# A change to a kernel

A Trainium2 kernel in raw Bass. Each change is traced through the code before it is run; then its result is given, and at the end why.

## The inputs

From the reference program:

~~~python
kernel_name = 'mk_flamingo_gated_d2_seqx_r8_46c3a9'
~~~

The reference program's inputs, by name, type and shape:

~~~text
x: float32 [16, 128, 256]
ctx_2048: float32 [16, 128, 256]
mask_Bx1x2048_fk1: float32 [16, 1, 256]
g_xattn: float32 [2]
g_ffn: float32 [2]
L0_xattn_Wq: float32 [128, 128]
L0_xattn_bq: float32 [128]
L0_xattn_Wk: float32 [128, 128]
L0_xattn_bk: float32 [128]
L0_xattn_Wv: float32 [128, 128]
L0_xattn_bv: float32 [128]
L0_ffn_gate_w: float32 [1024, 256]
L0_ffn_gate_b: float32 [1024]
L0_ffn_val_w: float32 [1024, 256]
L0_ffn_val_b: float32 [1024]
L0_ffn_out_w: float32 [256, 1024]
L0_ffn_out_b: float32 [256]
L1_xattn_q_w: float32 [256, 2048]
L1_xattn_q_b: float32 [2048]
L1_xattn_k_w: float32 [256, 2048]
L1_xattn_k_b: float32 [2048]
L1_xattn_v_w: float32 [256, 2048]
L1_xattn_v_b: float32 [2048]
L1_xattn_ki_w: float32 [256, 2048]
L1_xattn_ki_b: float32 [2048]
L1_xattn_vi_w: float32 [256, 2048]
L1_xattn_vi_b: float32 [2048]
L1_xattn_o_w: float32 [2048, 256]
L1_xattn_o_b: float32 [256]
L1_xattn_nq_s: float32 [2048]
L1_xattn_nkt_s: float32 [2048]
L1_xattn_nki_s: float32 [2048]
L1_ffn_positions: int32 [2, 128]
L1_ffn_ln1_w: float32 [256]
L1_ffn_ln2_w: float32 [256]
L1_ffn_q_w: float32 [3072, 256]
L1_ffn_kv_w: float32 [4160, 256]
L1_ffn_o_w: float32 [256, 2048]
L1_ffn_gate_w: float32 [16, 256]
L1_ffn_w1: float32 [16, 352, 256]
L1_ffn_w2: float32 [16, 256, 176]
L1_ffn_sh_gu_w: float32 [704, 256]
L1_ffn_sh_down_w: float32 [256, 352]
~~~

## The kernel

This version passes the check below. Parts that the changes do not touch are left out, as marked.

~~~python
import numpy as np
from contextlib import ExitStack
import concourse.bass as bass
from concourse import mybir
from concourse.bass import ds
F32 = mybir.dt.float32
F32R = mybir.dt.float32r
BF16 = mybir.dt.bfloat16
ALU = mybir.AluOpType
ACT = mybir.ActivationFunctionType
AX = mybir.AxisListType
P = 128
BATCHES, TOKENS, DIM = 16, 128, 256
KT = DIM // P
NEG = 1.0e6
A_HEADS, A_HD = 16, 8
# ... lines 17 to 21 left out
class Scope:
# ... lines 23 to 31 left out
    def ps(self, name, shape, dt=F32):
# ... lines 33 to 62 left out
A_LAG = 24
# ... lines 64 to 89 left out
def attend_channels(nc, res, io, gate, work):
    x_sb, ident = res["x"], res["ident"]
    with ExitStack() as stack:
# ... lines 93 to 125 left out
        mx = s.sb("mx", [P, 2, 2, A_HEADS])
# ... lines 127 to 132 left out
        num, den = (wraw[:, 512 * k:512 * k + 512].rearrange("p (b n) -> p b n", b=2) for k in range(2))
        rden = s.sb("rden", [P, DIM])
        add = s.sb("add", [P, DIM])
# ... lines 136 to 163 left out
        ALL = BATCHES * U
# ... lines 165 to 176 left out
        LAST = ALL + 2 - A_LAG
# ... lines 178 to 232 left out
        with nc.Block() as block:
            @block.sync
            def _(sp):
# ... lines 236 to 241 left out
                sp.dma_start(g[:, :], gate.broadcast_to([P, 1])).then_inc(ld_g, 16)
# ... lines 243 to 249 left out
                sp.dma_start(tm[:, rest, :].rearrange("p b n -> p (b n)"),
                             io["mask"][:, FIRST * DIM:].broadcast_to([P, (BATCHES - FIRST) * DIM])).then_inc(ld_m[1], 16)
# ... lines 252 to 258 left out
                def gather(b):
# ... lines 260 to 269 left out
                    if b < BATCHES - 1:
                        sp.dma_start(den[:, p, :], heads[p, 1]).then_inc(moved[p], 16)
# ... lines 272 to 282 left out
            def _(pool):
# ... lines 284 to 296 left out
                def rest_x(b):
                    pool.wait_ge(xm_ready, b + 1)
                    after(pool, q_psum, 2 * (b - 1))
                    pool.tensor_copy(xh[:, b % 2, :], xm[:, b % 2, :]).then_inc(xh_ready, 1)
                    pool.wait_ge(xh_ready, b + 1)
                    pool.tensor_tensor(xl[:, b % 2, :], xm[:, b % 2, :], xh[:, b % 2, :].bitcast(F32), ALU.subtract)\
                        .then_inc(xl_ready, 1)
# ... lines 304 to 345 left out
            def _(act):
# ... lines 347 to 350 left out
                act.dma_start(tm[:, lo, :].rearrange("p b n -> p (b n)"),
                              io["mask"][:, 0:FIRST * DIM].broadcast_to([P, FIRST * DIM])).then_inc(ld_m[0], 16)
# ... lines 353 to 431 left out
                act.dma_start(den[:, p, :], heads[p, 1]).then_inc(moved[p], 16)
            @block.tensor
            def _(pe):
# ... lines 435 to 506 left out
                def weigh(b, j):
                    pe.wait_ge(prob_ready, U * b + A_SLOTS * (j + 1))
                    o = out_bank(b, j // 2)
                    if j == 0:
                        pe.wait_ge(v_ready, b + 1)
                    if j % 2 == 0 and o is not out:
                        pe.wait_ge(k_stack, 2 * BATCHES)
                        pe.wait_ge(v_ready, BATCHES)
                    if j % 2 == 0 and o is out:
                        after(pe, out_copied, 2 * b + j // 2 if b < BATCHES - 1 else 2 * b - 1)
                    for t in range(2):
                        for v in range(A_SLOTS):
                            r = (v + 2) % A_SLOTS
                            mm = pe.matmul(o[A_ROWS * r:A_ROWS * r + A_ROWS, j % 2, :],
                                           vT[:, b % A_BUFS, t, A_TILES * r + j, :],
                                           prob[:, (U * b + A_SLOTS * j + v) % PR, t, :], start=(t == 0), stop=(t == 1),
                                           skip_group_check=True)
                    mm.then_inc(out_psum, 1)
# ... lines 525 to 547 left out
            def _(dve):
# ... lines 549 to 571 left out
                dve.tensor_tensor(wl[:, :], wraw[:, :], wh[:, :].bitcast(F32), ALU.subtract).then_inc(w_lo, 1)
# ... lines 573 to 595 left out
                def invert(b, k):
# ... lines 597 to 599 left out
                    dve.reciprocal(rden[:, c], den[:, b % 2, c]).then_inc(rden_ready, 1)
# ... lines 601 to 631 left out
def bit_linear_ffn(nc, res, gate_w, val_w, out_w, bias, bias_part, out_b, gate, blank_rows, work):
# ... lines 633 to 638 left out
    with ExitStack() as stack:
# ... lines 640 to 657 left out
        gw = s.sb("gw", [P, 3])
# ... lines 659 to 691 left out
        xT_ps = s.ps("xT", [P, KT, P], BF16)
# ... lines 693 to 718 left out
        with nc.Block() as block:
            @block.sync
            def _(sp):
# ... lines 722 to 725 left out
                sp.dma_start(g[:, :], gate.broadcast_to([P, 1])).then_inc(ld_b, 16)
                sp.dma_start(obb[:, :], out_b.broadcast_to([P, DIM])).then_inc(ld_b, 16)
# ... lines 728 to 968 left out
            def _(dve):
# ... lines 970 to 978 left out
                def bias_sums():
# ... lines 980 to 984 left out
                    dve.tensor_reduce(bsum[:, :], bsq[:, :, :], AX.X, ALU.add).then_inc(bsum_ready, 1)
                def gram_low(i):
                    dve.wait_ge(gram_hi, i + 1)
                    dve.tensor_tensor(work.low(i // KT, i % KT), g_bank[i][:, 0:GW],
                                      work.high(i // KT, i % KT).bitcast(F32), ALU.subtract).then_inc(gram_lo, 1)
# ... lines 990 to 992 left out
                def normalise(k):
                    a, b = PARTS[k]
                    dve.wait_ge(rstd_ready, k + 1)
                    for n in range(a, b):
                        if n == 10:
                            gram_low(2)
                        dve.tensor_scalar(xn[:, n, :], x_sb[:, n, :], mv[:, n, 0:1], rstd[:, n:n + 1],
                                          ALU.subtract, ALU.mult).then_inc(xn_ready, 1)
# ... lines 1001 to 1009 left out
                def scale_rest(k):
# ... lines 1011 to 1013 left out
                    dve.tensor_tensor(sparts[k][:, 1, :], sx[:, a:b], sparts[k][:, 0, :], ALU.subtract).then_inc(s_lo, 1)
                def weight_scale(k):
# ... lines 1016 to 1019 left out
                    dve.reciprocal(rgw[:, k:k + 1], gw[:, k:k + 1]).then_inc(rgw_ready, 1)
                    dve.tensor_scalar(gw127[:, k:k + 1], gw[:, k:k + 1], 1.0 / 127.0, None, ALU.mult).then_inc(w_own, 1)
                def clip_weights(k):
# ... lines 1023 to 1026 left out
                    dve.tensor_scalar(wq[:, k, :], tmp[:, k, :], ROUND, None, ALU.subtract).then_inc(weights_ready, 1)
# ... lines 1028 to 1047 left out
                def hidden(n, c):
                    cols = slice(HALF * c, HALF * c + HALF)
                    if c == 0:
                        dve.wait_ge(sc_ready, part_of(n))
                        after(dve, hr_ready, 2 * (n - 1))
                    dve.wait_ge(silu_ready, 2 * n + c + 1)
                    dve.wait_ge(v_psum, 2 * n + c + 1)
                    dve.scalar_tensor_tensor(h[:, n % 2, cols], gv[2 + c][:, :], sc[:, 1, n:n + 1], gs[:, cols],
                                             ALU.mult, ALU.mult).then_inc(h_ready, 1)
                def largest(n):
                    dve.wait_ge(h_ready, 2 * n + 2)
                    dve.tensor_reduce(gh[:, 0:1], h[:, n % 2, :], AX.X, ALU.max, apply_absolute_value=True).then_inc(gh_own, 1)
# ... lines 1060 to 1065 left out
                def quantise_h(n, c):
# ... lines 1067 to 1069 left out
                    dve.tensor_scalar(hq[:, cols], hr[:, cols], ROUND, 127.0, ALU.subtract, ALU.min).then_inc(hq_ready, 1)
# ... lines 1071 to 1101 left out
                dve.tensor_tensor(gwt[:, :], gw[:, 2:3], tg[:, :], ALU.mult).then_inc(gwt_ready, 1)
# ... lines 1103 to 1121 left out
GB = 4
GROUPS = BATCHES // GB
# ... lines 1124 to 1128 left out
def prepare_text_free(nc, work, x_sb, ident, xn, ctx_sb, own_T, image_T, rqs, nrqs, ob, g, loads, fetch):
    with ExitStack() as stack:
# ... lines 1131 to 1165 left out
        with nc.Block() as block:
# ... lines 1167 to 1209 left out
            def _(act):
# ... lines 1211 to 1217 left out
                def high_x(m):
                    act.wait_ge(turned_psum, m + 1)
                    act.activation(pair_of(own_T, m, 0), turned[m % 2][:, :, :, :].rearrange("p k b t -> p k (b t)"), ACT.Copy)\
                        .then_inc(hi_ready, 1)
# ... lines 1222 to 1292 left out
            def _(dve):
# ... lines 1294 to 1307 left out
                def low_x(m):
                    dve.wait_ge(hi_ready, m + 1)
                    dve.tensor_tensor(pair_of(own_T, m, 1), turned[m % 2][:, :, :, :].rearrange("p k b t -> p k (b t)"),
                                      pair_of(own_T, m, 0).bitcast(F32), ALU.subtract).then_inc(lo_ready, 1)
# ... lines 1312 to 1375 left out
EXPERTS, EXPERT_HID, SHARED_HID, TOPK = 16, 176, 352, 4
# ... lines 1377 to 1382 left out
class EarlyExpertData:
    def __init__(self, nc, gate_w, gu_w, down_w, ln2_w):
# ... lines 1385 to 1403 left out
        top = nc.sbuf_top
        self.spare = top - 256
        self.gw = at("gw", [P, KT, 2, EXPERTS], F32R, top - 256)
# ... lines 1407 to 1436 left out
def attend_tokens(nc, x_sb, ident, image_T, own_T, first, cols, gate, work, rqs, nrqs, ln1, before, early):
    QC = 4 * HD
    scale = float(QHD) ** -0.5
    with ExitStack() as stack:
# ... lines 1441 to 1455 left out
        mx = s.sb("mx", [P, 2, GB])
# ... lines 1457 to 1495 left out
        exp_ready, rsum_ready, prob_ready = (s.sem(n) for n in ("exp_ready", "rsum_ready", "prob_ready"))
# ... lines 1497 to 1512 left out
        PAIRS = BATCHES // 2
# ... lines 1514 to 1556 left out
        with nc.Block() as block:
            @block.sync
            def _(sp):
                sp.dma_start(allb[:, :, :], cols).then_inc(ld_b, 16)
                sp.dma_start(g[:, :], gate.broadcast_to([P, 1])).then_inc(ld_b, 16)
                sp.dma_start(wb, ln1.broadcast_to([P, DIM])).then_inc(ld_n, 16)
                def load(layer, i, part):
                    q = i + QUADS * layer
                    if part == "qk":
                        sp.wait_ge(wqk_lo, q * 4)
                        first.load_qk(sp, layer, i)
                    elif part == "v":
                        sp.wait_ge(wo_lo, q * 4)
                        first.load_v(sp, layer, i)
                    else:
                        sp.wait_ge(wv_lo, q + 1)
                        sp.dma_start(raw_vo[:, :].rearrange("p (h c) -> p h c", h=4), first.w[layer][3][:, ds(i * 4, 4), :])\
                          .then_inc(ld_o, 16)
# ... lines 1575 to 1589 left out
                sp.wait_ge(x_lo, PAIRS)
# ... lines 1591 to 1593 left out
                sp.dma_start(early.ln2[:, :], early.ln2_w.broadcast_to([P, DIM])).then_inc(ld_n, 16)
# ... lines 1595 to 1598 left out
            def _(act):
# ... lines 1600 to 1624 left out
                def copy_k(t, layer, k):
# ... lines 1626 to 1628 left out
                    if layer == 0:
                        ins = act.activation(o, i_, ACT.Identity, bias=bqk[:, 1, k % 4:k % 4 + 1])
                    else:
                        ins = act.activation(o, i_, ACT.Copy)
                    ins.then_inc(k_ready, 1)
                def exponentials(t, layer, k):
                    g_, p = k // 4, k % 2
                    act.wait_ge(nb_ready, t + 1)
                    for b in range(GB):
                        r = GB * g_ + b
                        ins = act.activation(prob[:, p, b, :], prob[:, p, b, :], ACT.Exp, bias=nb[:, p, b:b + 1],
                                             scale=row_scale[layer][:, r:r + 1], accum_out=sums[:, p, b:b + 1])
                    ins.then_inc(exp_ready, 1)
# ... lines 1642 to 1645 left out
                def round_oT(t, layer, k):
                    act.wait_ge(oT_psum, t + 1)
                    after(act, acc_psum, t - 1)
                    if layer == 0:
                        ins = act.activation(oT_h[:, k % 2, :, :], oT_ps[:, :, :], ACT.Identity,
                                             bias=bv[:, k % 4:k % 4 + 1])
                    else:
                        ins = act.activation(oT_h[:, k % 2, :, :], oT_ps[:, :, :], ACT.Copy)
                    ins.then_inc(oT_hi, 1)
# ... lines 1655 to 1661 left out
                def high_x(m):
                    act.wait_ge(turned_psum, m + 1)
                    act.activation(pair_of(own_T, m % 8, 0), turned.rearrange("p k b t -> p k (b t)"), ACT.Copy)\
                        .then_inc(x_hi, 1)
                def high_shared(n):
                    if n == 0:
# ... lines 1668 to 1670 left out
                        act.activation(early.gw[:, :, 0, :], early.raw_g[:, :, :], ACT.Copy).then_inc(gw_hi, 1)
# ... lines 1672 to 1712 left out
            def _(pool):
# ... lines 1714 to 1720 left out
                def split_v(layer, i):
                    pool.wait_ge(wv_hi, i + QUADS * layer + 1)
                    pool.tensor_tensor(wqkv_l[:, 2, :, :], raw_vo[:, :].rearrange("p (k c) -> p k c", k=KT),
                                       wqkv_h[:, 2, :, :].bitcast(F32), ALU.subtract).then_inc(wv_lo, 1)
# ... lines 1725 to 1742 left out
                def low_shared(n):
                    pool.wait_ge(gu_hi, n + 1)
                    if n == 0:
                        pool.wait_ge(gw_hi, 1)
                        pool.tensor_tensor(early.gw[:, :, 1, :], early.raw_g[:, :, :], early.gw[:, :, 0, :].bitcast(F32),
                                           ALU.subtract).then_inc(early_lo, 1)
                    pool.tensor_tensor(early.half_gu(early.gu_l, n), early.half_gu(early.raw_gu, n),
                                       early.half_gu(early.gu_h, n).bitcast(F32), ALU.subtract).then_inc(early_lo, 1)
# ... lines 1751 to 1778 left out
            def _(pe):
# ... lines 1780 to 1793 left out
                def project_v(n, layer, g_, b, turns):
# ... lines 1795 to 1797 left out
                    tok = slice(P * b, P * b + P)
# ... lines 1799 to 1811 left out
                def scores(t, k):
# ... lines 1813 to 1816 left out
                    for b in range(GB):
                        tok = slice(P * b, P * b + P)
# ... lines 1819 to 1826 left out
                def weigh(t, k):
                    g_, h, p = (k // 4) % 4, k % 4, k % 2
                    pe.wait_ge(pT_ready, t + 1)
                    if h == 0:
                        pe.wait_ge(v_ready, t + 4)
                    after(pe, oT_lo, t)
                    c = slice(HD * h, HD * h + HD)
                    for b in range(GB):
                        mm = pe.matmul(oT_ps[:, b, :], v[:, g_ % 2, b, c], pT[:, p, b, :], start=True, stop=True)
                    mm.then_inc(oT_psum, 1)
# ... lines 1837 to 1904 left out
            def _(dve):
# ... lines 1906 to 1912 left out
                def scale_k(i, h):
# ... lines 1914 to 1916 left out
                    for n in range(2):
                        for kt in range(KT):
                            ins = dve.tensor_tensor(raw_qk[:, 1, kt, c], raw_qk[:, 1, kt, c], knorm[:, n, c], ALU.mult)
                            if n == 0:
                                ins.then_inc(half_scaled, 1)
                        if n == 0:
                            dve.wait_ge(half_scaled, i * 8 + 2 * h + 2)
                    ins.then_inc(kw_scaled, 1)
                def split_qk(layer, i, h):
                    dve.wait_ge(wqk_hi, (i + QUADS * layer) * 4 + h + 1)
                    c = slice(HD * h, HD * h + HD)
                    for kt in range(KT):
                        ins = dve.tensor_tensor(wqkv_l[:, 0:2, kt, c], raw_qk[:, :, kt, c],
                                                wqkv_h[:, 0:2, kt, c].bitcast(F32), ALU.subtract)
                    ins.then_inc(wqk_lo, 1)
# ... lines 1932 to 1945 left out
                def copy_q(t, layer, k):
                    dve.wait_ge(qk_psum, 2 * t + 1)
                    after(dve, s_psum, t - 1)
                    if layer == 0:
                        ins = dve.tensor_scalar(qk[:, k % 2, 0, :], qk_ps[0][:, :], bqk[:, 0, k % 4:k % 4 + 1], None,
                                                ALU.add)
                    else:
                        ins = dve.tensor_copy(qk[:, k % 2, 0, :], qk_ps[0][:, :])
                    ins.then_inc(q_ready, 1)
# ... lines 1955 to 1958 left out
                def shift(t, layer, k):
# ... lines 1960 to 1966 left out
                    dve.tensor_reduce(mx[:, p, :], prob[:, p, :, :], AX.X, ALU.max).then_inc(mx_ready, 1)
                    dve.wait_ge(mx_ready, t + 1)
                    dve.tensor_tensor(nb[:, p, :], mx[:, p, :], neg_scale[layer][:, GB * g_:GB * g_ + GB], ALU.mult)\
                       .then_inc(nb_ready, 1)
                def invert_sums(t, k):
                    dve.wait_ge(exp_ready, t + 1)
                    dve.reciprocal(rsum[:, k % 2, :], sums[:, k % 2, :]).then_inc(rsum_ready, 1)
                def rest_oT(t, layer, k):
                    dve.wait_ge(oT_hi, t + 1)
                    o, i_, hi = oT_l[:, k % 2, :, :], oT_ps[:, :, :], oT_h[:, k % 2, :, :].bitcast(F32)
                    if layer == 0:
                        ins = dve.scalar_tensor_tensor(o, i_, bv[:, k % 4:k % 4 + 1], hi, ALU.add, ALU.subtract)
                    else:
                        ins = dve.tensor_tensor(o, i_, hi, ALU.subtract)
                    ins.then_inc(oT_lo, 1)
# ... lines 1982 to 2030 left out
                def rest_x(m):
                    dve.wait_ge(x_hi, m + 1)
                    dve.tensor_tensor(pair_of(own_T, m % 8, 1), turned.rearrange("p k b t -> p k (b t)"),
                                      pair_of(own_T, m % 8, 0).bitcast(F32), ALU.subtract).then_inc(x_lo, 1)
                def body(layer, i):
                    last = following(layer, i) is None
                    q = i + QUADS * layer
                    for k in range(16):
# ... lines 2039 to 2044 left out
                        if now in TURN:
                            rest_x(TURN[now])
                        if end in FLIP:
                            rest_x(PAIRS + FLIP[end])
# ... lines 2049 to 2091 left out
                dve.wait_ge(x_lo, PAIRS + len(FLIP))
def token_attentions(nc, res, work, ctx_in, w, cols, key_norm, out_b, gate, ln1, before, early):
    x_sb, ident = res["x"], res["ident"]
    with ExitStack() as stack:
# ... lines 2096 to 2101 left out
        first = QuadWeights(nc, stack, "cw", w, key_norm)
        with ExitStack() as inner:
# ... lines 2104 to 2109 left out
            def fetch(sp):
                sp.dma_start(ctx_sb[:, :, 0:DIM], ctx_in.rearrange("b p n -> p b n")).then_inc(ld_c, 16)
                sp.dma_start(ob[:, :], out_b.broadcast_to([P, DIM])).then_inc(ld_b, 16)
                sp.dma_start(g[:, :], gate.broadcast_to([P, 1])).then_inc(ld_b, 16)
# ... lines 2114 to 2116 left out
PAIRS_ALL = BATCHES * TOKENS * TOPK
# ... lines 2118 to 2121 left out
RAW_BUFS = 3
IN_FLIGHT = 3
TABLE = 80
# ... lines 2125 to 2128 left out
LOWERED, LATE = 9, 10
RAW_ROOM, LATE_ROOM = 5, 4
class ExpertWeights:
    def __init__(self, nc, stack, w, w2):
# ... lines 2133 to 2148 left out
        self.ld_e = [s.sem(f"ld_e{k}") for k in range(RAW_BUFS)]
        self.ld_late = [s.sem(f"ld_late{k}") for k in range(EXPERTS - LATE)]
        self.w_hi, self.w_lo, self.w_last = s.sem("w_hi"), s.sem("w_lo"), s.sem("w_last")
    def raw_of(self, n):
        if LATE <= n < LATE + LATE_ROOM:
            return self.loose[:, W_COLS * (n - LATE):W_COLS * (n - LATE) + W_COLS]
        if n >= LATE + LATE_ROOM:
            return self.raw[:, n - LATE - LATE_ROOM + 1, :]
        return self.raw[:, n % RAW_BUFS, :]
    def load(self, sp, n):
        sem = self.ld_e[n % RAW_BUFS] if n < LATE else self.ld_late[n - LATE]
        sp.dma_start(self.raw_of(n), self.w[SPLIT_ORDER[n]]).then_inc(sem, 16)
    def loaded(self, eng, n):
        if n < LATE:
            eng.wait_ge(self.ld_e[n % RAW_BUFS], 16 * (n // RAW_BUFS + 1))
        else:
            eng.wait_ge(self.ld_late[n - LATE], 16)
    def drained(self, sp, n):
        if n < LOWERED:
            sp.wait_ge(self.w_lo, n + 1)
        else:
            sp.wait_ge(self.w_last, n - LOWERED + 1)
# ... lines 2171 to 2189 left out
    def split_lo(self, eng, early, n):
        e = SPLIT_ORDER[n]
        eng.wait_ge(self.w_hi, n + 1)
        eng.tensor_tensor(early.expert(e, 1), self.raw_of(n), early.expert(e, 0).bitcast(F32), ALU.subtract)\
# ... lines 2194 to 2196 left out
def sort_and_share(nc, stack, x_sb, ident, first, early, consts, gate, slots, filled):
    PAD = EXPERTS + 4
    DEEP = 8
    LABEL = 127 * P
    UNITS_S = GROUPS * SH_TILES
    LAST = GROUPS - 1
    PAIRS = BATCHES // 2
    TURNS = (4, 5, 6, 7)
    xT, rows, gw = early.x, early.rows, early.gw
# ... lines 2206 to 2211 left out
    cons = s.sb("cons", [P, P + BATCHES * TOPK])
# ... lines 2213 to 2219 left out
    logits = s.sb("logits", [P, BATCHES, EXPERTS])
    mx = s.sb("mx", [P, BATCHES])
    sh = s.sb("sh", [P, BATCHES, EXPERTS])
    e = s.sb("e", [P, BATCHES, PAD])
    top = s.sb("top", [P, BATCHES, 8])
    rep = s.sb("rep", [P, BATCHES, PAD])
    den = s.sb("den", [P, BATCHES])
    rden = s.sb("rden", [P, BATCHES])
    sel = s.sb("sel", [P, BATCHES, EXPERTS])
    chosen = s.sb("chosen", [P, BATCHES, EXPERTS], BF16)
# ... lines 2230 to 2235 left out
    place = sh
    first4 = s.sb("first4", [P, BATCHES, 8])
    tile_of = s.sb("tile_of", [P, BATCHES, TOPK])
    lane_of = s.sb("lane_of", [P, BATCHES, TOPK])
    back = nc.alloc_sbuf_tensor_at("e_back", [P, BATCHES, TOPK], F32, offset=early.spare)
    lanes_end, names_end = DEEP * TOPK * P // 2, DEEP * TOPK * (P + TABLE) // 2
    in_lane = first.loose[:, 0:lanes_end].bitcast(BF16).rearrange("p (n k c) -> p n k c", n=DEEP, k=TOPK)
    named = first.loose[:, lanes_end:names_end].bitcast(BF16).rearrange("p (n k c) -> p n k c", n=DEEP, k=TOPK)
# ... lines 2244 to 2247 left out
    due = s.sb("due", [1, PLANES, Y_BUFS])
    g_ps = [s.ps(f"g{k}", [P, GT]) for k in range(2)]
    u_ps = [s.ps(f"u{k}", [P, GT]) for k in range(2)]
    l_ps = s.ps("l", [P, BATCHES, 2, EXPERTS])
    c_ps = s.ps("c", [P, 2 * BATCHES, EXPERTS])
    acc = s.ps("acc", [P, GB, DIM])
    turned = {m: a.rearrange("p (k b t) -> p k b t", k=KT, b=2)
              for m, a in zip(TURNS, (g_ps[1][:, :], u_ps[1][:, :], acc[:, 0:2, :].rearrange("p b c -> p (b c)"),
                                      acc[:, 2:4, :].rearrange("p b c -> p (b c)")))}
    n_ps = l_ps[:, 0, 0, :]
    f_bank = l_ps[:, :, :, :].rearrange("p b a e -> p (b a e)")
    f_ps = f_bank[:, 0:TABLE]
    ld_c, ld_t = s.sem("ld_c"), s.sem("ld_t")
    half_set, own_stats, var_ready, rstd_ready = (s.sem(n) for n in ("half_set", "own_stats", "var_ready",
                                                                     "rstd_ready"))
    xn_ready, turned_psum, x_hi, x_lo = s.sem("xn_ready"), s.sem("turned_psum"), s.sem("x_hi"), s.sem("x_lo")
    l_psum = s.sem("l_psum")
    consts_set, own, shifted, exp_ready = s.sem("consts_set"), s.sem("own"), s.sem("shifted"), s.sem("exp_ready")
    tanh_ready, tri_ready, chosen_ready = s.sem("tanh_ready"), s.sem("tri_ready"), s.sem("chosen_ready")
    c_psum, n_psum = s.sem("c_psum"), s.sem("n_psum")
    meta_ready = s.sem("meta_ready")
    lane_ready, named_ready = s.sem("lane_ready"), s.sem("named_ready")
    back_ready, apart, act_lane_ready = s.sem("back_ready"), s.sem("apart"), s.sem("act_lane_ready")
    found_psum, ids_ready, rows_stored = s.sem("found_psum"), s.sem("ids_ready"), s.sem("rows_stored")
# ... lines 2272 to 2281 stand in the diff
    def room(eng, n):
        if n in FREE:
            eng.wait_ge(u_psum, SH_TILES * FREE[n])
        if n == LATE + LATE_ROOM:
            eng.wait_ge(hid_lo, UNITS_S)
        if n == LATE + LATE_ROOM + 1:
            eng.wait_ge(acc_psum, UNITS_S)
    def sync(sp):
        sp.dma_start(cons[:, :], consts[:, 0:P + BATCHES * TOPK]).then_inc(ld_c, 16)
        sp.dma_start(steps[:, :], consts[:, P + BATCHES * TOPK:]).then_inc(ld_c, 16)
        sp.dma_start(g[:, :], gate.broadcast_to([P, 1])).then_inc(ld_t, 16)
# ... lines 2293 to 2304 stand in the diff
        first.load(sp, LATE + LATE_ROOM)
        sp.wait_ge(found_psum, BATCHES)
        for n in range(LATE, LATE + LATE_ROOM):
            first.load(sp, n)
        first.drained(sp, LATE - RAW_BUFS + 1)
        first.load(sp, LATE + LATE_ROOM + 1)
    def gpsimd(pool):
# ... lines 2312 to 2323 left out
        pool.wait_ge(turned_psum, len(TURNS))
# ... lines 2325 to 2327 left out
    def down(pe, t):
        (g_, j), p = divmod(t, SH_TILES), t % 2
        r = slice(0, width(j))
        if t == 0:
            pe.wait_ge(x_lo, len(TURNS))
# ... lines 2333 to 2343 left out
    def tensor(pe):
        def turn(i):
            m = TURNS[i]
            if i >= 2:
                pe.wait_ge(xn_ready, 2 * (i - 1))
            for b in range(2):
                for k in range(KT):
                    mm = pe.transpose(turned[m][:, k, b, :], rows[:, 2 * m + b, P * k:P * k + P], ident[:, :])
            mm.then_inc(turned_psum, 1)
        def score(m):
            after(pe, x_lo, m - TURNS[0] + 1)
            for b in range(2 * m, 2 * m + 2):
                tok = slice(P * (b % GB), P * (b % GB) + P)
                for k in range(KT):
# ... lines 2358 to 2369 stand in the diff
            pe.matmul(c_ps[:, 0:BATCHES, :], tri[:, :], chosen[:, :, :], start=True, stop=False,
                      skip_group_check=True)
            for b in range(BATCHES - 1):
                left = BATCHES - 1 - b
                mm = pe.matmul(c_ps[:, b + 1:BATCHES, :], ones[:, :],
                               chosen[:, b:b + 1, :].broadcast_to([P, left, EXPERTS]), start=False,
                               stop=(b == BATCHES - 2), skip_group_check=True)
            mm.then_inc(c_psum, 1)
        def find(b):
# ... lines 2379 to 2383 left out
            for k in range(TOPK):
                mm = pe.matmul(f_ps, in_lane[:, b % DEEP, k, :], named[:, b % DEEP, k, :],
                               start=(b == 0 and k == 0), stop=(b == BATCHES - 1 and k == TOPK - 1),
                               skip_group_check=True)
            mm.then_inc(found_psum, 1)
        def gates_and_values(t):
            (g_, j), p = divmod(t, SH_TILES), t % 2
            r, c = slice(0, width(j)), slice(SH_ROWS * j, SH_ROWS * j + width(j))
            if t == 1:
                pe.wait_ge(x_lo, 2)
            if j == 0 and g_ == LAST:
                pe.wait_ge(x_lo, len(TURNS))
            for n, ps, free, done in ((0, g_ps, silu_ready, g_psum), (1, u_ps, hid_ready, u_psum)):
                after(pe, free, t - 1)
                for kt in range(KT):
                    h, l = gu_h[:, n, kt, c], gu_l[:, n, kt, c]
                    pe.matmul(ps[p][r, :], h, xT[:, g_, 0, kt, :], start=(kt == 0), stop=False)
# ... lines 2401 to 2418 stand in the diff
            if t >= 2:
                down(pe, t - 2)
# ... lines 2421 to 2428 stand in the diff
        def high_x(i):
            m = TURNS[i]
            act.wait_ge(turned_psum, i + 1)
            act.activation(pair_of(xT, m, 0), turned[m].rearrange("p k b t -> p k (b t)"), ACT.Copy).then_inc(x_hi, 1)
        def gates(t):
            r = slice(0, width(t % SH_TILES))
            act.wait_ge(g_psum, t + 1)
            after(act, hid_lo, t - 1)
            act.activation(silu[r, t % 2, :], g_ps[t % 2][r, :], ACT.Silu).then_inc(silu_ready, 1)
        def round_hid(t):
            r = slice(0, width(t % SH_TILES))
            act.wait_ge(hid_ready, t + 1)
            after(act, acc_psum, t - 1)
            act.activation(hid_h[r, t % 2, :], hid[r, t % 2, :], ACT.Copy).then_inc(hid_hi, 1)
        def locate_lanes(b):
            n = ACT_LANES.index(b)
            after(act, found_psum, b - DEEP + 1)
            for k in range(TOPK):
                ins = act.activation(in_lane[:, b % DEEP, k, :], marks[:, TABLE:TABLE + P], ACT.Abs,
                                     bias=back[:, b, k:k + 1])
            ins.then_inc(apart, 1)
# ... lines 2450 to 2461 stand in the diff
            .then_inc(marks_ready, 1)
# ... lines 2463 to 2476 stand in the diff
            if LOCATE <= t < LOCATE + GROUPS:
                for b in range(GB * (t - LOCATE) + 1, GB * (t - LOCATE) + GB):
                    locate_lanes(b)
            for n in HIGH.get(t, ()):
                room(act, n)
                first.split_hi(act, early, n)
        round_hid(UNITS_S - 1)
    def last_highs(act):
        for n in range(LATE, EXPERTS):
            room(act, n)
            first.split_hi(act, early, n)
    def vector(dve):
        links = [0]
        def chained(ins):
            links[0] += 1
            ins.then_inc(own, 1)
            dve.wait_ge(own, links[0])
        def rest_x(i):
            m = TURNS[i]
            dve.wait_ge(x_hi, i + 1)
            dve.tensor_tensor(pair_of(xT, m, 1), turned[m].rearrange("p k b t -> p k (b t)"),
                              pair_of(xT, m, 0).bitcast(F32), ALU.subtract).then_inc(x_lo, 1)
        def hidden(t):
            p, r = t % 2, slice(0, width(t % SH_TILES))
            dve.wait_ge(silu_ready, t + 1)
            dve.wait_ge(u_psum, t + 1)
            after(dve, hid_lo, t - 1)
            dve.tensor_tensor(hid[r, p, :], silu[r, p, :], u_ps[p][r, :], ALU.mult).then_inc(hid_ready, 1)
        def rest_hid(t):
            p, r = t % 2, slice(0, width(t % SH_TILES))
            dve.wait_ge(hid_hi, t + 1)
            dve.tensor_tensor(hid_l[r, p, :], hid[r, p, :], hid_h[r, p, :].bitcast(F32), ALU.subtract)\
               .then_inc(hid_lo, 1)
# ... lines 2510 to 2517 left out
        def tables(k):
            if k == 0:
                dve.tensor_tensor(passed[:, :, 1:EXPERTS],
                                  ends[:, 0:EXPERTS - 1].unsqueeze(1).broadcast_to([P, TABLE, EXPERTS - 1]),
                                  times.unsqueeze(2).broadcast_to([P, TABLE, EXPERTS - 1]), ALU.is_le)\
                   .then_inc(table_own, 1)
            if k == 1:
                dve.wait_ge(table_own, 1)
                dve.tensor_tensor(first.pick[:, :, :], passed[:, :, 0:EXPERTS], passed[:, :, 1:EXPERTS + 1],
                                  ALU.subtract).then_inc(table_own, 1)
            if k == 2:
                dve.tensor_reduce(owner[:, :], passed[0:1, :, 1:EXPERTS], AX.X, ALU.add).then_inc(table_own, 1)
            if k == 3:
# ... lines 2531 to 2535 left out
                last = EXPERTS - TOPK
# ... lines 2537 to 2543 left out
                dve.tensor_scalar(first.until[:, :, :], due[:, :, :], ROUND, 16.0, ALU.subtract, ALU.mult)\
                   .then_inc(table_own, 1)
        for b in range(GB):
            dve.bn_stats(stats[:, b, :], x_sb[:, GB * LAST + b, :]).then_inc(own_stats, 1)
        for b in range(GB):
            dve.wait_ge(own_stats, b + 1)
            dve.bn_aggr(mv[:, b, :], stats[:, b, :]).then_inc(own_stats, 1)
        dve.wait_ge(own_stats, 2 * GB)
# ... lines 2552 to 2586 stand in the diff
        chained(dve.scalar_tensor_tensor(sel[:, :, :], rep[:, :, 0:EXPERTS], -1.5, e[:, :, 0:EXPERTS],
                                         ALU.is_lt, ALU.mult))
# ... lines 2589 to 2596 stand in the diff
        chained(dve.tensor_scalar(count[:, :], count[:, :], ROUND, None, ALU.add))
        chained(dve.tensor_scalar(count[:, :], count[:, :], ROUND, None, ALU.subtract))
        square = steps[:, 0:EXPERTS * EXPERTS].rearrange("p (a b) -> p a b", a=EXPERTS)
        chained(dve.tensor_tensor(stairs[:, :, :], count[:, :].unsqueeze(1).broadcast_to([P, EXPERTS, EXPERTS]),
                                  square, ALU.mult))
        chained(dve.tensor_reduce(ends[:, :], stairs[:, :, :], AX.X, ALU.add))
        chained(dve.tensor_tensor(base[:, :], ends[:, :], count[:, :], ALU.subtract))
        chained(dve.tensor_scalar(base[:, :], base[:, :], float(P), 1.0, ALU.mult, ALU.add))
        dve.wait_ge(c_psum, 1)
        chained(dve.tensor_tensor(place[:, :, :], c_ps[:, 0:BATCHES, :],
                                  base[:, :].unsqueeze(1).broadcast_to([P, BATCHES, EXPERTS]), ALU.add))
        chained(dve.tensor_tensor(place[:, :, :], place[:, :, :], chosen[:, :, :], ALU.mult))
        for b in range(BATCHES):
            ins = dve.max(first4[:, b, :], place[:, b, :])
        chained(ins)
        chained(dve.tensor_scalar(tile_of[:, :, :], first4[:, :, 0:TOPK], 1.0 / P, -64.5 / P, ALU.mult, ALU.add))
        chained(dve.tensor_scalar(tile_of[:, :, :], tile_of[:, :, :], ROUND, None, ALU.add))
        chained(dve.tensor_scalar(tile_of[:, :, :], tile_of[:, :, :], ROUND, None, ALU.subtract))
        chained(dve.scalar_tensor_tensor(lane_of[:, :, :], tile_of[:, :, :], -float(P), first4[:, :, 0:TOPK],
                                         ALU.mult, ALU.add))
        dve.tensor_scalar(back[:, :, :], lane_of[:, :, :], -1.0, None, ALU.mult).then_inc(back_ready, 1)
        def locate(b):
            after(dve, found_psum, b - DEEP + 1)
            if b not in ACT_LANES:
                for k in range(TOPK):
                    ins = dve.tensor_scalar(in_lane[:, b % DEEP, k, :], marks[:, TABLE:TABLE + P], lane_of[:, b, k:k + 1],
                                            None, ALU.is_equal)
                ins.then_inc(lane_ready, 1)
            for k in range(TOPK):
                c = P + b + BATCHES * k
                ins = dve.tensor_scalar(named[:, b % DEEP, k, :], marks[:, 0:TABLE], tile_of[:, b, k:k + 1], cons[:, c:c + 1],
                                        ALU.is_equal, ALU.mult)
            ins.then_inc(named_ready, 1)
        dve.wait_ge(marks_ready, 1)
        def identify():
            dve.wait_ge(found_psum, BATCHES)
            chained(dve.tensor_scalar(wanted[:, 0, :], f_ps.bitcast(mybir.dt.int32), 2.0 ** -16, 1.0 - LABEL,
                                      ALU.mult, ALU.add))
            chained(dve.tensor_scalar(wanted[:, 0, :], wanted[:, 0, :], 0.0, None, ALU.max))
            chained(dve.tensor_scalar(wanted[:, 1, :], wanted[:, 0, :], 1.0 / PLANE, -(PLANE / 2 + 0.5) / PLANE,
                                      ALU.mult, ALU.add))
            chained(dve.tensor_scalar(wanted[:, 1, :], wanted[:, 1, :], ROUND, None, ALU.add))
            chained(dve.tensor_scalar(wanted[:, 1, :], wanted[:, 1, :], ROUND, 0.0, ALU.subtract, ALU.max))
            dve.scalar_tensor_tensor(first.ids[:, :], wanted[:, 1, :], -float(PLANE), wanted[:, 0, :],
                                     ALU.mult, ALU.add).then_inc(ids_ready, 1)
            dve.wait_ge(ids_ready, 1)
            chained(dve.tensor_tensor(wanted[:, 1, :], wanted[:, 0, :], offset, ALU.add))
            chained(dve.scalar_tensor_tensor(wanted[:, 1, :], wanted[:, 0, :], 0.5, wanted[:, 1, :],
                                             ALU.is_ge, ALU.mult))
# ... lines 2646 to 2658 stand in the diff
            if t == LOCATE + GROUPS:
                identify()
            if t >= SH_TILES + 1 and t % SH_TILES == 1:
                add_group(t // SH_TILES - 1)
            for k in TABLES.get(t, ()):
                tables(k)
        first.split_lo(dve, early, LOWERED)
        rest_hid(UNITS_S - 1)
        dve.wait_ge(table_own, 7 + Y_BUFS)
    def last_lows(dve):
        for n in range(LATE, EXPERTS):
            first.split_lo(dve, early, n)
    def last_group(dve):
        dve.wait_ge(acc_psum, UNITS_S)
        b = slice(GB * LAST, GB * LAST + GB)
# ... lines 2674 to 2680 left out
    done.turn_ps = [a.rearrange("p (k t) -> p k t", t=P)
                    for a in (f_bank, c_ps[:, :, :].rearrange("p b e -> p (b e)"), g_ps[0][:, :])]
# ... lines 2683 to 2688 left out
def routed_experts(nc, stack, x_sb, ident, first, big, sort, before, slots, results, out):
# ... lines 2690 to 2769 left out
    def gpsimd(pool):
        def gather(t):
            if t == X_OWN:
                pool.wait_ge(first.w_last, LATE + LATE_ROOM - LOWERED)
# ... lines 2774 to 2793 left out
    def scalar(act):
# ... lines 2795 to 2816 left out
        for h, (b, w, bank) in enumerate(SUMS):
# ... lines 2818 to 2831 left out
    def tensor(pe):
        def gates_and_values(t):
            if t == 0:
                pe.wait_ge(sort.table_own, sort.tables_made)
                pe.wait_ge(sort.hid_lo, sort.units)
                pe.wait_ge(first.w_lo, LOWERED)
                pe.wait_ge(first.w_last, EXPERTS - LOWERED)
            if t % BATCH_LOAD == 0:
                n = min(BATCH_LOAD, NT - t)
                for row, table, top in ((0, at_gu, 2 * W_COLS), (1, at_d, D_COLS)):
                    _, got = nc.values_load_multi_w_load_instructions(
                        first.etab[0:1, row, t:t + n], engines=(mybir.EngineType.PE,), min_val=0,
                        max_val=top * (EXPERTS - 1),
                        skip_runtime_bounds_check_because="a count of at most fifteen ends times the block width")
                    for k in range(n):
                        table[t + k] = got[k]
            pe.wait_ge(x_lo, t + 1)
            after(pe, hid_ready, t - 2)
            v, p, n = at_gu[t], t % 3, 2 * EXPERT_HID
            for kt in range(KT):
                h = big[:, ds(v + n * kt, n)]
                l = big[:, ds(v + (W_COLS + n * kt), n)]
                pe.matmul(gu_ps[p][:, 0:n], xh[:, p, kt, :], h, start=(kt == 0), stop=False)
                pe.matmul(gu_ps[p][:, 0:n], xh[:, p, kt, :], l, start=False, stop=False)
                mm = pe.matmul(gu_ps[p][:, 0:n], xl[:, p, kt, :], h, start=False, stop=(kt == KT - 1))
            mm.then_inc(gu_psum, 1)
# ... lines 2858 to 2875 left out
        for i in range(NT + 4):
            if 0 <= i < NT:
                gates_and_values(i)
# ... lines 2879 to 2887 left out
        for b, w, bank in SUMS:
# ... lines 2889 to 2904 left out
    def rest_x(dve, t):
        dve.wait_ge(x_hi, t + 1)
        dve.tensor_tensor(xl[:, t % 3, :, :], xT_of(t), xh[:, t % 3, :, :].bitcast(F32),
                          ALU.subtract).then_inc(x_lo, 1)
    def vector(dve):
        def hidden(t):
            dve.wait_ge(silu_ready, t + 1)
            dve.wait_ge(picked, t + 1)
            after(dve, hT_psum, t - 2)
            dve.scalar_tensor_tensor(hid[:, t % 3, :], silu[:, t % 2, :], wd[:, t % D_BUFS:t % D_BUFS + 1],
                                     gu_ps[t % 3][:, EXPERT_HID:2 * EXPERT_HID], ALU.mult, ALU.mult)\
               .then_inc(hid_ready, 1)
# ... lines 2917 to 2921 left out
        for i in range(NT + 2):
            if 0 <= i < NT:
                hidden(i)
            if i + 3 < NT:
                pick_weight(dve, i + 3)
            if i + 3 < NT:
                rest_x(dve, i + 3)
# ... lines 2929 to 2942 left out
    loop.turn_ahead, loop.round_x, loop.pick_weight, loop.rest_x, loop.ahead = turn_ahead, round_x, pick_weight, rest_x, AHEAD
# ... lines 2944 to 2949 left out
        first = ExpertWeights(nc, middle, expert_w, expert_d)
# ... lines 2951 to 2994 left out
        before = nc.dram_tensor("x_before", (BATCHES, TOKENS, DIM), F32, kind="Internal").ap()
# ... lines 2996 to 3007 left out
def lay_out(inputs):
# ... lines 3009 to 3066 left out
    w1, w2, sh, sd = f[pre + "w1"], f[pre + "w2"], f[pre + "sh_gu_w"], f[pre + "sh_down_w"]
# ... lines 3068 to 3098 left out
~~~

## The check

Each version is built for the chip and then run in the instruction-level simulator with its race detector on. The run must end, and the outputs must be finite and agree with the reference within bounds. A version can fail by a data race, a semaphore race, a deadlock, NaN or inf, wrong values, a read of memory that it has not written, or a refusal by the build. The simulator fills memory that was never written with NaN and refuses most reads of bytes that still belong to an earlier tile.

## Change 1, to the kernel above

~~~diff
--- before.py
+++ after.py
@@ -2272,10 +2272,11 @@
     g_psum, u_psum, silu_ready, hid_ready = s.sem("g_psum"), s.sem("u_psum"), s.sem("silu_ready"), s.sem("hid_ready")
     hid_hi, hid_lo, acc_psum, x_added = s.sem("hid_hi"), s.sem("hid_lo"), s.sem("acc_psum"), s.sem("x_added")
     table_own, marks_ready = s.sem("table_own"), s.sem("marks_ready")
-    TALLY, LOCATE = 3, 3
+    LOCATE = 3
+    BATCHES_OF = ((0, GB * LAST), (GB * LAST, BATCHES))
     ACT_LANES = [b for b in range(BATCHES) if b % GB != 0]
     FREE = {6: 1, 7: 2, 8: 2, 9: 3, 10: GROUPS, 11: GROUPS, 12: GROUPS, 13: GROUPS}
-    HIGH = {2: (2, 3), 3: (4, 5), 4: (6,), 7: (7,), 8: (8,), 10: (9,)}
+    HIGH = {2: (2, 3), 3: (4,), 4: (5, 6), 7: (7,), 8: (8,), 10: (9,)}
     TABLES = {8: (0,), 9: (1, 2), 10: (3,)}
     def width(j):
         return min(SH_ROWS, SHARED_HID - SH_ROWS * j)
@@ -2293,12 +2294,15 @@
         for n in range(RAW_BUFS):
             first.load(sp, n)
         sp.dma_start(first.down[:, :], first.w2).then_inc(first.ld_d, 16)
+        for n in range(RAW_BUFS, RAW_BUFS + 2):
+            first.drained(sp, n - RAW_BUFS)
+            first.load(sp, n)
         sp.wait_ge(meta_ready, 1)
         sp.wait_ge(xn_ready, GB)
         sp.dma_start(slots[1:1 + BATCHES * TOKENS, :].rearrange("(g p b) c -> p g b c", g=GROUPS, b=GB),
                      rows[:, :, :].rearrange("p (g b) c -> p g b c", b=GB))\
             .then_inc(rows_stored, 16)
-        for n in range(RAW_BUFS, LATE):
+        for n in range(RAW_BUFS + 2, LATE):
             first.drained(sp, n - RAW_BUFS)
             first.load(sp, n)
         first.drained(sp, LATE - RAW_BUFS)
@@ -2358,12 +2362,12 @@
                     pe.matmul(l_ps[:, b, :, :], xT[:, b // GB, 0, k, tok], gw[:, k, :, :], start=(k == 0), stop=False)
                     mm = pe.matmul(l_ps[:, b, :, :], xT[:, b // GB, 1, k, tok], gw[:, k, :, :], start=False,
                                    stop=(k == KT - 1))
-            if m == PAIRS - 1:
+            if GB * LAST in (2 * m + 2, 2 * m + 2 - GB):
                 mm.then_inc(l_psum, 1)
         def tally():
             pe.wait_ge(tri_ready, 1)
             pe.wait_ge(consts_set, 4)
-            pe.wait_ge(chosen_ready, 1)
+            pe.wait_ge(chosen_ready, len(BATCHES_OF))
             for b in range(BATCHES):
                 mm = pe.matmul(n_ps, ones[:, :], chosen[:, b, :], start=(b == 0), stop=(b == BATCHES - 1))
             mm.then_inc(n_psum, 1)
@@ -2401,18 +2405,20 @@
                     pe.matmul(ps[p][r, :], h, xT[:, g_, 1, kt, :], start=False, stop=False)
                     mm = pe.matmul(ps[p][r, :], l, xT[:, g_, 0, kt, :], start=False, stop=(kt == KT - 1))
                 mm.then_inc(done, 1)
-        for m in range(4):
-            score(m)
         turn(0)
         turn(1)
-        gates_and_values(0)
+        score(0)
+        score(1)
         turn(2)
         turn(3)
-        for m in TURNS:
+        for m in range(2, PAIRS):
             score(m)
+        gates_and_values(0)
         for t in range(1, UNITS_S + 1):
             if t < UNITS_S:
                 gates_and_values(t)
+            if t == 1:
+                tally()
             if LOCATE < t <= LOCATE + GROUPS:
                 find(GB * (t - LOCATE - 1))
                 find(GB * (t - LOCATE - 1) + 1)
@@ -2421,8 +2427,6 @@
             if LOCATE < t <= LOCATE + GROUPS:
                 find(GB * (t - LOCATE - 1) + 2)
                 find(GB * (t - LOCATE - 1) + 3)
-            if t == TALLY - 1:
-                tally()
     def last_down(pe):
         down(pe, UNITS_S - 1)
     def scalar(act):
@@ -2450,12 +2454,8 @@
             act.wait_ge(apart, n + 1)
             act.activation(in_lane[:, b % DEEP, :, :], in_lane[:, b % DEEP, :, :], ACT.Relu, bias=1.0, scale=-1.0)\
                .then_inc(act_lane_ready, 1)
-        high_x(0)
-        high_x(1)
-        gates(0)
-        high_x(2)
-        high_x(3)
-        round_hid(0)
+        for i in range(len(TURNS)):
+            high_x(i)
         act.wait_ge(ld_c, 32)
         act.activation(tri[:, :], cons[:, 0:P], ACT.Copy).then_inc(tri_ready, 1)
         act.activation(marks[:, :], steps[:, EXPERTS * EXPERTS:EXPERTS * EXPERTS + TABLE + P], ACT.Copy)\
@@ -2463,14 +2463,15 @@
         first.split_hi(act, early, 0)
         act.wait_ge(xn_ready, GB)
         first.split_hi(act, early, 1)
-        act.wait_ge(shifted, 1)
-        act.activation(e[:, :, 0:EXPERTS], sh[:, :, :], ACT.Exp).then_inc(exp_ready, 1)
+        for n, (a, z) in enumerate(BATCHES_OF):
+            act.wait_ge(shifted, n + 1)
+            act.activation(e[:, a:z, 0:EXPERTS], sh[:, a:z, :], ACT.Exp).then_inc(exp_ready, 1)
         act.wait_ge(ld_t, 16)
         act.activation(first.tg[:, :], g[:, :], ACT.Tanh).then_inc(tanh_ready, 1)
+        gates(0)
         for t in range(1, UNITS_S):
             gates(t)
-            if t >= 2:
-                round_hid(t - 1)
+            round_hid(t - 1)
             if t == LOCATE:
                 act.wait_ge(marks_ready, 1)
                 act.wait_ge(back_ready, 1)
@@ -2552,35 +2553,41 @@
         dve.tensor_tensor(var[:, :], mv[:, :, 0], mv[:, :, 0], ALU.mult).then_inc(own_stats, 1)
         dve.wait_ge(own_stats, 2 * GB + 1)
         dve.scalar_tensor_tensor(var[:, :], var[:, :], 1e-6, mv[:, :, 1], ALU.add, ALU.add).then_inc(var_ready, 1)
+        rest_x(0)
+        rest_x(1)
         dve.wait_ge(rstd_ready, 1)
         for b in range(GB):
             n = GB * LAST + b
             dve.scalar_tensor_tensor(rows[:, n, 0:DIM], x_sb[:, n, :], rstd[:, b:b + 1], early.ln2[:, :],
                                      ALU.mult, ALU.mult).then_inc(xn_ready, 1)
-        rest_x(0)
-        rest_x(1)
-        hidden(0)
         rest_x(2)
         rest_x(3)
-        rest_hid(0)
-        dve.wait_ge(l_psum, 1)
-        chained(dve.tensor_copy(logits[:, :, :], l_ps[:, :, 0, :]))
-        chained(dve.tensor_tensor(logits[:, :, :], logits[:, :, :], l_ps[:, :, 1, :], ALU.add))
-        chained(dve.tensor_reduce(mx[:, :], logits[:, :, :], AX.X, ALU.max))
-        dve.tensor_tensor(sh[:, :, :], logits[:, :, :], mx[:, :].unsqueeze(2).broadcast_to([P, BATCHES, EXPERTS]),
-                          ALU.subtract).then_inc(shifted, 1)
-        dve.wait_ge(exp_ready, 1)
+        def weigh(n):
+            a, z = BATCHES_OF[n]
+            dve.wait_ge(l_psum, n + 1)
+            chained(dve.tensor_copy(logits[:, a:z, :], l_ps[:, a:z, 0, :]))
+            chained(dve.tensor_tensor(logits[:, a:z, :], logits[:, a:z, :], l_ps[:, a:z, 1, :], ALU.add))
+            chained(dve.tensor_reduce(mx[:, a:z], logits[:, a:z, :], AX.X, ALU.max))
+            dve.tensor_tensor(sh[:, a:z, :], logits[:, a:z, :], mx[:, a:z].unsqueeze(2).broadcast_to([P, z - a, EXPERTS]),
+                              ALU.subtract).then_inc(shifted, 1)
+        def choose(n):
+            a, z = BATCHES_OF[n]
+            dve.wait_ge(exp_ready, n + 1)
+            for b in range(a, z):
+                ins = dve.max(top[:, b, :], e[:, b, 0:EXPERTS])
+            chained(ins)
+            chained(dve.tensor_reduce(den[:, a:z], top[:, a:z, 0:TOPK], AX.X, ALU.add))
+            chained(dve.memset(top[:, a:z, TOPK:8], -1.0))
+            for b in range(a, z):
+                ins = dve.match_replace(rep[:, b, :], top[:, b, :], e[:, b, :], -2.0)
+            chained(ins)
+            dve.tensor_scalar(chosen[:, a:z, :], rep[:, a:z, 0:EXPERTS], -1.5, None, ALU.is_lt).then_inc(chosen_ready, 1)
+        weigh(0)
         dve.wait_ge(consts_set, 4)
-        for b in range(BATCHES):
-            ins = dve.max(top[:, b, :], e[:, b, 0:EXPERTS])
-        chained(ins)
-        chained(dve.tensor_reduce(den[:, :], top[:, :, 0:TOPK], AX.X, ALU.add))
-        chained(dve.memset(top[:, :, TOPK:8], -1.0))
-        for b in range(BATCHES):
-            ins = dve.match_replace(rep[:, b, :], top[:, b, :], e[:, b, :], -2.0)
-        chained(ins)
-        dve.tensor_scalar(chosen[:, :, :], rep[:, :, 0:EXPERTS], -1.5, None, ALU.is_lt).then_inc(chosen_ready, 1)
-        hidden(1)
+        choose(0)
+        weigh(1)
+        choose(1)
+        hidden(0)
         chained(dve.reciprocal(rden[:, :], den[:, :]))
         dve.wait_ge(tanh_ready, 1)
         chained(dve.tensor_scalar(rden[:, :], rden[:, :], first.tg[:, 0:1], None, ALU.mult))
@@ -2589,8 +2596,8 @@
         dve.tensor_tensor(rows[:, :, DIM:DIM + EXPERTS], sel[:, :, :],
                           rden[:, :].unsqueeze(2).broadcast_to([P, BATCHES, EXPERTS]), ALU.mult)\
            .then_inc(meta_ready, 1)
-        hidden(2)
-        rest_hid(1)
+        hidden(1)
+        rest_hid(0)
         dve.wait_ge(n_psum, 1)
         dve.wait_ge(ld_c, 32)
         chained(dve.tensor_scalar(count[:, :], n_ps, 1.0 / P, 63.5 / P, ALU.mult, ALU.add))
@@ -2646,13 +2653,11 @@
             dve.tensor_tensor(first.dest[:, :], wanted[:, 1, :], trash, ALU.add).then_inc(ids_ready, 1)
         for t in range(2, UNITS_S):
             rounds = LOCATE <= t < LOCATE + GROUPS
-            if t > 2:
-                hidden(t)
+            hidden(t)
             if rounds:
                 locate(GB * (t - LOCATE))
                 locate(GB * (t - LOCATE) + 1)
-            if t > 2:
-                rest_hid(t - 1)
+            rest_hid(t - 1)
             if rounds:
                 locate(GB * (t - LOCATE) + 2)
                 locate(GB * (t - LOCATE) + 3)
~~~

### Trace

1. Hunks in the diff's order:
- Constants: `TALLY` is dropped, `BATCHES_OF = ((0, GB * LAST), (GB * LAST, BATCHES))` is added, and `HIGH` moves block 5 from t=3 to t=4.
- `sync`: loads 3 and 4 move ahead of the wait on `meta_ready`.
- `score`: `l_psum` is now incremented under a new condition. `tally` waits for `chosen_ready` at 2.
- PE order: turns 0 and 1, scores 0 and 1, turns 2 and 3, scores 2 to 7, then `gates_and_values(0)`. `tally()` sits at t=1, before the finds and downs.
- ACT: the four `high_x` run first, `Exp` runs in two slices, `gates(0)` follows tanh, and `round_hid(t - 1)` runs from t=1.
- DVE: `rest_x(0)` and `rest_x(1)` precede the `rstd_ready` wait. `weigh(n)` and `choose(n)` run on slices of `logits`, `mx`, `sh`, `top`, `den`, `rep`, `chosen` and on the `l_ps` bank. `hidden` and `rest_hid` move later.

2. Constants. GB=4, BATCHES=16 and GROUPS=4 give LAST=3 and GB*LAST=12. The slices are 0:12 and 12:16, and PAIRS=8. The `l_psum` condition is `12 in (2m+2, 2m-2)`. m=0 gives (2,-2), no; m=5 gives (12,8), yes; m=6 gives (14,10), no; m=7 gives (16,12), yes. There are thus two increments, after batches 0..11 and after 12..15. The waits `n + 1` = 1 and 2 match.

3. Does the new opening deadlock? PE runs turns 0 and 1 without an `xn_ready` wait. ACT `high_x(0)`, `high_x(1)` wait for `turned_psum` 1 and 2; DVE `rest_x(0)`, `rest_x(1)` wait for `x_hi` 1 and 2. DVE then waits for `rstd_ready`. Its producer is not among the printed ACT lines, so it lies in left-out Pool lines. DVE next raises `xn_ready` to 4. Turn 2 needs 2 and turn 3 needs 4. `high_x(2)`, `high_x(3)` and `rest_x(2)`, `rest_x(3)` follow, and `x_lo` reaches 4. Score 4 needs 1 and score 7 needs 4. No cycle appears.

4. Does the later pipeline close? ACT waits for `shifted` 1, then 2; DVE does `weigh(0)`, `choose(0)`, `weigh(1)`, `choose(1)`. `choose(0)` needs `exp_ready` 1, reachable after `weigh(0)`. PE `gates_and_values(0)` and `(1)` need no earlier silu, and then `tally` needs `chosen_ready` 2, which comes before `hidden(0)` on DVE. `gates(0)` then gives `silu_ready` 1, `hidden(0)` gives `hid_ready` 1, and `round_hid(0)` gives `hid_hi` 1 after `gates(1)`. `hidden(1)` and `rest_hid(0)` give `hid_lo` 1, which releases `gates(2)`. At t=3 ACT waits for `back_ready` after `gates(3)`. That gate needs `hid_lo` 2 from `rest_hid(1)` in DVE's loop at t=2, after `back` was written. At t=15-style later trips the order is the old one. The pipeline does not lock.

5. Loads 3 and 4: `first.drained(sp, 0)` and `(1)` need `w_lo` 1 and 2, which follow `split_hi` 0 and 1 on ACT. The second needs `xn_ready` 4. The raw slots 0 and 1 are thereby free when reloaded. The Pool's own order is left out, but nothing printed makes it wait on these loads. Block 5 at t=4 takes its load after `drained(2)`, fed by block 2 at t=2.

6. Are the slices written before they are read? `choose(n)` writes `top[:, a:z]`, then `den`, then `rep` and `chosen`, each chained on `own`. `e[:, b, 16:20]` is covered by `consts_set` 4 before `choose(0)`. `den` is whole before `reciprocal`: the last writer of `den[:, 12:16]` is chained. `place = sh` is rewritten only after `c_psum`, past both exps. The operands keep three dimensions and legal engines.

7. Reuse of banks: `gates_and_values(1)` writes `g_ps[1]` and `u_ps[1]`, the homes of turns 4 and 5, after `x_lo` 2. Downs write `acc`, home of turns 6 and 7, after `x_lo` 4. Both close. `n_ps` overlays `l_ps[:, 0, 0, :]`, but `tally` waits for `chosen_ready` 2, which follows every `l_ps` read in `weigh(1)`.

8. Question: does anything keep PE off the `l_ps` bank while `weigh(0)` reads it? `l_ps` is `[P, 16, 2, 16]` fp32, 512 values, 2048 bytes per partition, exactly one bank. After score 5 PE increments `l_psum` to 1 and continues with scores 6 and 7, which write `l_ps[:, 12:16, :, :]` on all 128 partitions. Their waits are `x_lo` 3 and 4. On DVE, `rest_x(2)` and `rest_x(3)` precede `weigh(0)`, so those values are already reached, or become so, without regard to `weigh(0)`. DVE passes `dve.wait_ge(l_psum, 1)` and runs `tensor_copy(logits[:, 0:12, :], l_ps[:, 0:12, 0, :])` and then the add that reads `l_ps[:, 0:12, 1, :]`.

9. The columns are disjoint: batches 0..11 are read and 12..15 written. The bank and all four quadrants are the same. The Trainium skill (PSUM) says a TensorE write and a VectorE read in one bank × quadrant at one time collide even at disjoint columns, with no arbitration, so ordering must be by bank. No semaphore stands from `weigh(0)` to score 6 or back; `l_psum` at 1 orders only scores 0 to 5 before the read. Before the change the sole increment came after score 7, so all writes preceded all reads.

10. Is overlap only theoretical? By DVE's order, `x_lo` 4 comes before `weigh(0)` starts, so once `weigh(0)` starts PE has nothing left to wait for in scores 6 and 7. Scores 6 and 7 are 16 matmuls with their weight loads, next in PE's order after the increment, while DVE starts the copy on that same increment. They meet on the normal schedule.

11. Weighing: the waits, slices and loads trace clean. The unordered PE writes and DVE reads of the `l_ps` bank remain, and occur before any later effect. The forecast is a PSUM bank conflict. The remaining doubt is whether disjoint columns in one bank are counted, which the skill's rule says they are.

Verdict before the run: it fails with a data race (chance of passing: 13 in 100).

### Result

The version failed with a data race.

~~~text
PsumBankConflict: PSUM bank conflict (core 0): DVE READ(e_l) and the earlier PE WRITE(e_l) both use PSUM bank 4, partitions 0-31, and nothing orders them: the earlier instruction is PE instruction #8542 and engine DVE is only synchronized with PE instructions through #8526.
Prior Instruction I-20213 :  PE Matmult out=[dt.float32@e_l_set+480:[[512, 128], [1, 32]]] in=[dt.float32r@early_gw_79_set+32:[[64, 128], [1, 32]], dt.float32r@early_x_70_set+8064:[[8192, 128], [1, 128]]] start_tensor_calc=False stop_tensor_calc=True tile_size=(128, 128) tile_position=(0, 0)  update:S[e_l_psum]++1
Current Instruction I-26471 : DVE TensorCopy wait:S[e_l_psum]>=1 out=[dt.float32@e_logits_set:[[256, 128], [1, 192]]] in=[dt.float32@e_l_set:[[512, 128], [32, 12], [1, 16]]]  update:S[e_own]++1
~~~

## Trying a fix

Steps 8 to 10 found it. PE #8542 writes batch 15 (`e_l` offset 480); DVE's twelve-batch copy is ordered only through #8526, `score(5)`. The repair separates their banks: `c_ps` stays idle until `tally`, so batches 12 to 15 score there and the early slice survives.

~~~diff
--- before.py
+++ after.py
@@ -2275,4 +2275,5 @@
     LOCATE = 3
     BATCHES_OF = ((0, GB * LAST), (GB * LAST, BATCHES))
+    scored = (l_ps[:, :, :, :], c_ps[:, :, :].rearrange("p (b a) e -> p b a e", a=2))
     ACT_LANES = [b for b in range(BATCHES) if b % GB != 0]
     FREE = {6: 1, 7: 2, 8: 2, 9: 3, 10: GROUPS, 11: GROUPS, 12: GROUPS, 13: GROUPS}
@@ -2360,6 +2361,7 @@
                 tok = slice(P * (b % GB), P * (b % GB) + P)
                 for k in range(KT):
-                    pe.matmul(l_ps[:, b, :, :], xT[:, b // GB, 0, k, tok], gw[:, k, :, :], start=(k == 0), stop=False)
-                    mm = pe.matmul(l_ps[:, b, :, :], xT[:, b // GB, 1, k, tok], gw[:, k, :, :], start=False,
+                    o = scored[b // (GB * LAST)][:, b, :, :]
+                    pe.matmul(o, xT[:, b // GB, 0, k, tok], gw[:, k, :, :], start=(k == 0), stop=False)
+                    mm = pe.matmul(o, xT[:, b // GB, 1, k, tok], gw[:, k, :, :], start=False,
                                    stop=(k == KT - 1))
             if GB * LAST in (2 * m + 2, 2 * m + 2 - GB):
@@ -2566,6 +2568,6 @@
             a, z = BATCHES_OF[n]
             dve.wait_ge(l_psum, n + 1)
-            chained(dve.tensor_copy(logits[:, a:z, :], l_ps[:, a:z, 0, :]))
-            chained(dve.tensor_tensor(logits[:, a:z, :], logits[:, a:z, :], l_ps[:, a:z, 1, :], ALU.add))
+            chained(dve.tensor_copy(logits[:, a:z, :], scored[n][:, a:z, 0, :]))
+            chained(dve.tensor_tensor(logits[:, a:z, :], logits[:, a:z, :], scored[n][:, a:z, 1, :], ALU.add))
             chained(dve.tensor_reduce(mx[:, a:z], logits[:, a:z, :], AX.X, ALU.max))
             dve.tensor_tensor(sh[:, a:z, :], logits[:, a:z, :], mx[:, a:z].unsqueeze(2).broadcast_to([P, z - a, EXPERTS]),
~~~

`weigh(0)` reads only the `l_ps` bank, which PE leaves after `score(5)`; scores 6 and 7 write the `c_ps` bank. `tally` overwrites both banks only after `chosen_ready` 2, behind every logit read. No PSUM is added and no count changes. The risks are a left-out use of `c_ps` before `tally`, the four-dimensional view, or a second fault in the moved pipeline; none shows in the printed lines, so a pass is likely. Chance of passing: 84 in 100.

The patched version passed the check.

The run confirms that the `l_ps` conflict is gone and that no second fault shows in the check; the patched version was not run on a chip. The patch cures the fault by separating the banks. It adds no wait and keeps both slices and the early first one. That `c_ps` is idle until `tally` was read from the printed lines, with some lines left out; the passing run bears it out.

## Why change 1 failed

The deciding rule is the Trainium skill's PSUM page: order two engines by bank and quadrant, since disjoint columns still collide. Before the change the sole increment stood behind `if m == PAIRS - 1:`, so every score's write preceded `weigh`'s reads. The page says that the hardware does not arbitrate, raises an error and mostly returns wrong data to readers, so on a chip the run would end in that error, with wrong logits likely, whenever the two overlap (not run).

The trace in hindsight. Steps 8 to 10 decided it, and the 16 matmuls of step 10 recount correctly: two scores, two batches, two `k`, two matmuls. Step 4 is unsupported in "At t=15-style later trips": `UNITS_S` is `GROUPS * SH_TILES`, and `SH_TILES` is left out, so the printed code does not show that the loop reaches t=15. Step 6 is false in "each chained on `own`": the write of `chosen` increments `chosen_ready` instead, which does no harm because `tally` waits for it and DVE reads `chosen` again only after `c_psum`. Step 6 also rests on left-out lines for what `consts_set` counts. Step 3 rested on a left-out `rstd_ready` producer, and step 5 on left-out Pool lines and the left-out body of `split_hi`; the patched version, which keeps both orders, ran to its end. Step 10's "They meet on the normal schedule" is an inference: the message shows that nothing orders the two, not that they overlap in time. The first result settles step 11's doubt: disjoint columns in one bank are counted.

To carry over. When one completion signal over a PSUM tile is split so that a reader may start on part of it, check whether the parts still to be written share that reader's bank and quadrants.
